# A change to a kernel

A Trainium2 kernel in raw Bass. Each change is traced through the code before it is run; then its result is given, and at the end why.

## The inputs

From the reference program:

~~~python
kernel_name = 'mk_xattn_seq_d4_seqx_r8_57d083'
~~~

The reference program's inputs, by name, type and shape:

~~~text
x: float32 [4, 256, 256]
ctx_2048: float32 [4, 256, 256]
mask_BxS2_bf1: bool [4, 256]
mask_Bx1xSxS2_ff0: float32 [4, 1, 256, 256]
L0_xattn_ln1_scale: float32 [256]
L0_xattn_ln1_offset: float32 [256]
L0_xattn_wq1: float32 [256, 2048]
L0_xattn_bq1: float32 [2048]
L0_xattn_wk1: float32 [256, 2048]
L0_xattn_bk1: float32 [2048]
L0_xattn_wv1: float32 [256, 2048]
L0_xattn_bv1: float32 [2048]
L0_xattn_wo1: float32 [2048, 256]
L0_xattn_bo1: float32 [256]
L0_xattn_bias_k1: float32 [1, 1, 16, 128]
L0_xattn_bias_v1: float32 [1, 1, 16, 128]
L0_xattn_ln2_scale: float32 [256]
L0_xattn_ln2_offset: float32 [256]
L0_xattn_wq2: float32 [256, 2048]
L0_xattn_bq2: float32 [2048]
L0_xattn_wk2: float32 [256, 2048]
L0_xattn_bk2: float32 [2048]
L0_xattn_wv2: float32 [256, 2048]
L0_xattn_bv2: float32 [2048]
L0_xattn_wo2: float32 [2048, 256]
L0_xattn_bo2: float32 [256]
L0_xattn_bias_k2: float32 [1, 1, 16, 128]
L0_xattn_bias_v2: float32 [1, 1, 16, 128]
L0_xattn_ln_mlp_scale: float32 [256]
L0_xattn_ln_mlp_offset: float32 [256]
L0_xattn_w_fc1: float32 [256, 1024]
L0_xattn_b_fc1: float32 [1024]
L0_xattn_w_fc2: float32 [1024, 256]
L0_xattn_b_fc2: float32 [256]
L1_xattn_ln1_w: float32 [256]
L1_xattn_ln1_b: float32 [256]
L1_xattn_ln2_w: float32 [256]
L1_xattn_ln2_b: float32 [256]
L1_xattn_maa_x: float32 [256]
L1_xattn_maa_w1: float32 [256, 160]
L1_xattn_maa_w2: float32 [5, 32, 256]
L1_xattn_maa_stack: float32 [5, 256]
L1_xattn_time_decay: float32 [256]
L1_xattn_decay_w1: float32 [256, 64]
L1_xattn_decay_w2: float32 [64, 256]
L1_xattn_faaaa: float32 [32, 8]
L1_xattn_Wr: float32 [256, 256]
L1_xattn_Wk: float32 [256, 256]
L1_xattn_Wv: float32 [256, 256]
L1_xattn_Wg: float32 [256, 256]
L1_xattn_Wo: float32 [256, 256]
L1_xattn_gn_w: float32 [256]
L1_xattn_gn_b: float32 [256]
L1_xattn_ffn_maa_k: float32 [256]
L1_xattn_ffn_maa_r: float32 [256]
L1_xattn_ffn_Wk: float32 [256, 256]
L1_xattn_ffn_Wr: float32 [256, 256]
L1_xattn_ffn_Wv: float32 [256, 256]
L2_xattn_Wq: float32 [256, 256]
L2_xattn_Wk: float32 [256, 256]
L2_xattn_Wv: float32 [256, 256]
L2_xattn_Wo: float32 [256, 256]
L2_xattn_ln_gamma: float32 [256]
L2_xattn_ln_beta: float32 [256]
L2_xattn_gate: float32 [1]
L3_xattn_Wq: float32 [256, 256]
L3_xattn_bq: float32 [256]
L3_xattn_Wk: float32 [256, 64]
L3_xattn_bk: float32 [64]
L3_xattn_Wv: float32 [256, 64]
L3_xattn_bv: float32 [64]
L3_xattn_Wo: float32 [256, 256]
L3_xattn_bo: float32 [256]
L3_xattn_gamma: float32 [256]
L3_xattn_beta: float32 [256]
~~~

## The kernel

This version passes the check below. Parts that the changes do not touch are left out, as marked.

~~~python
from contextlib import ExitStack
import numpy as np
import concourse.bass as bass
from concourse import mybir
F32 = mybir.dt.float32
F32R = mybir.dt.float32r
U8 = mybir.dt.uint8
ALU = mybir.AluOpType
ACT = mybir.ActivationFunctionType
AX = mybir.AxisListType
P = 128
B, S, D = 4, 256, 256
TOK = B * S
NT = TOK // P
# ... lines 15 to 18 left out
EPS0 = 1e-5
HALF = TOK // 2
BANK = 512
# ... lines 22 to 34 left out
class Chip:
    def __init__(self, nc, stack):
        self.nc = nc
        def sb(name, shape, dt=F32):
            return stack.enter_context(nc.sbuf_tensor(name, shape, dt))
        self.x = sb("x_rows", [P, NT, D])
        self.ctx = sb("ctx_rows", [P, NT, D])
        self.ident = sb("ident", [P, P])
        self.vecs = sb("vecs_T", [P, NC, NV])
        self.hvecs = sb("hvecs_T", [P, NHV])
        self.rows = sb("rows_bc", [P, len(ROWS), D])
        self.expo = sb("minus_half", [P, NT])
        self.psum = stack.enter_context(nc.psum_tensor("psum", [P, 8, BANK], F32))
        self.semaphores = []
# ... lines 49 to 54 stand in the diff
        self.nc.all_engine_barrier()
        self.semaphores = []
    def vec(self, name, c, i=0):
        r = VROWS[name] + i
        return self.vecs[:, c, r:r + 1]
# ... lines 60 to 71 stand in the diff
        return t[:, n % 2, (n // 2) * HALF:(n // 2 + 1) * HALF]
    def gpsimd(self, pool):
        for h in range(2):
            four = slice(4 * h, 4 * h + 4)
            pool.wait_ge(self.var_ok, h + 1)
            pool.tensor_tensor(self.rstd[:, four], self.ve[:, four], self.chip.expo[:, four], ALU.pow).then_inc(self.rstd_ok, 1)
        if self.hi is not None:
            for n in (0, 2):
                pool.wait_ge(self.hi_ok, n + 1)
                pool.tensor_tensor(self.piece(self.lo, n), self.full[:, n, :], self.piece(self.hi, n).bitcast(F32), ALU.subtract)
    def statistics(self, dve, h):
        if self.ready:
            dve.wait_ge(self.ready[0], self.ready[1] + 2 * h + 2)
        for j in range(4 * h, 4 * h + 4):
            dve.bn_stats(self.bn[:, j, :], self.rows[:, j, :]).then_inc(self.stats, 1)
        for j in range(4 * h, 4 * h + 4):
            dve.wait_ge(self.stats, j + 1)
            dve.bn_aggr(self.mv[:, j, :], self.bn[:, j, :]).then_inc(self.aggr, 1)
# ... lines 90 to 96 stand in the diff
        for n in range(4 if self.hi is not None else 0):
            dve.wait_ge(self.full_ok, n + 1)
            dve.tensor_copy(self.piece(self.hi, n), self.full[:, n, :]).then_inc(self.hi_ok, 1)
            if n % 2:
                dve.wait_ge(self.hi_ok, n + 1)
                dve.tensor_tensor(self.piece(self.lo, n), self.full[:, n, :], self.piece(self.hi, n).bitcast(F32), ALU.subtract)
    def tensor(self, pe):
        for n in range(4):
            half, c = n // 2, n % 2
            pe.wait_ge(self.normed, half * 4 + 4)
            for t in range(4):
                mm = pe.transpose(self.chip.psum[:, self.bank + n, t * P:(t + 1) * P], self.xn[:, half * 4 + t, c * P:(c + 1) * P], self.chip.ident[:, :])
            mm.then_inc(self.turned, 1)
    def scalar(self, act):
        for n in range(4):
            half, c = n // 2, n % 2
            src = self.chip.psum[:, self.bank + n, :]
            act.wait_ge(self.turned, n + 1)
            if self.hi is not None:
# ... lines 116 to 156 stand in the diff
HT = HALF // P
LOOPS = 4 * NQ
U = QUAD * HB
KW = S + 2
def layer0_orders():
    base = ("S0 S1 O0 S2 O1 V0 T0 V1 S3 V2 T1 S4 V3 Q0 T2 S5 Q1 K0 T3 S6 K1 A0 T4 A1 "
            "S7 T5 Q2 Q3 T6 K2 T7 K3 A2 A3").split()
    last = ("S0 S1 O0 S2 O1 V0 T0 V1 S3 V2 T1 S4 V3 T2 S5 T3 S6 A0 T4 "
            "S7 A1 T5 F0 F1 T6 F2 A2 F3 T7 P0 F4 F5 A3 F6 F7").split()
    def put(order, behind, *new):
        at = order.index(behind) + 1
# ... lines 168 to 189 left out
def stage_layer0(chip, d, raw, prefetch):
    nc, ps = chip.nc, chip.psum
# ... lines 192 to 205 left out
    with ExitStack() as st:
        sb = lambda n, s, t=F32: st.enter_context(nc.sbuf_tensor(f"a_{n}", s, t))
        sem = lambda n: chip.semaphore(f"a_{n}")
# ... lines 209 to 221 left out
        pb = sb("prob_bias", [P, 2, HT, H0])
# ... lines 223 to 226 left out
        pb_T = sb("prob_bias_T", [33, HALF])
        bn, mv, ve, rstd = sb("ln_bn", [P, HT, 6]), sb("ln_mean_var", [P, HT, 2]), sb("ln_var_eps", [P, HT]), sb("ln_rstd", [P, HT])
        ln_full = sb("ln_full", [P, NC, HALF])
        xn = chip.ctx
        u, UB = ln_full, NC
        w2b_hi, w2b_lo = (t[:, 0:2, :].rearrange("p c (f n) -> p (c f) n", n=D) for t in (v_hi, v_lo))
        ld = {n: sem(f"ld_w{n}") for n in 'qkvo'}
        split = {n: sem(f"w{n}_split") for n in 'qkvo'}
# ... lines 235 to 245 stand in the diff
        head = lambda i, h: NQ * (i % NQ) + h
        LN_NAMES = ['ln1', 'ln1', 'ln2', 'ln2', 'ln_mlp', 'ln_mlp']
# ... lines 248 to 264 left out
        with nc.Block() as block:
            @block.sync
            def _(sp):
                def weights(n, j):
                    if j:
                        sp.wait_ge(split[n], j)
                    if n == 'o' and (j - 1, 'B0') in USE:
                        sp.wait_ge(acc_full, USE[j - 1, 'B0'] + 1)
                    if j == LOOPS:
                        if n in 'qk':
                            src = d[L + 'w_fc1'].rearrange("(c p) n -> p c n", p=P)[:, :, 'qk'.index(n) * BANK:('qk'.index(n) + 1) * BANK]
                        else:
                            src = d[L + 'w_fc2'].rearrange("(f p) n -> p f n", p=P)[:, 'vo'.index(n) * 4:('vo'.index(n) + 1) * 4, :]
                    elif n == 'o':
                        src = d[f"{L}wo{att_of(j) + 1}"].rearrange("(h k) n -> k h n", k=K0)[:, QUAD * (j % NQ):QUAD * (j % NQ + 1), :]
                    else:
                        src = d[f"{L}w{n}{att_of(j) + 1}"].rearrange("(c p) n -> p c n", p=P)[:, :, BANK * (j % NQ):BANK * (j % NQ + 1)]
                    dst = raw[n][:, :, :]
                    if j == LOOPS and n == 'v':
                        dst = dst.rearrange("p c (f n) -> p (c f) n", n=D)
                    sp.dma_start(dst, src).then_inc(ld[n], 16)
                def rows(dst, name, h, done):
                    sp.dma_start(dst[:, h * HT:(h + 1) * HT, :], tiles_of(d[name])[:, h * HT:(h + 1) * HT, :]).then_inc(done, 16)
                rows(chip.ctx, 'ctx_2048', 0, ld_ctx[0])
                weights('k', 0)
                rows(chip.x, 'x', 0, ld_x[0])
                weights('q', 0)
                weights('v', 0)
                weights('o', 0)
                rows(chip.ctx, 'ctx_2048', 1, ld_ctx[1])
                rows(chip.x, 'x', 1, ld_x[1])
                for j in range(1, LOOPS + 1):
                    for n in 'qkvo':
                        weights(n, j)
                for n in 'qkvo':
                    sp.wait_ge(split[n], LOOPS + 1)
                prefetch(sp)
            @block.gpsimd
            def _(pool):
# ... lines 304 to 311 left out
                def cut(src, hi, lo, ends=None):
                    pool.tensor_tensor(hi, src, one[:, 0:1].unsqueeze(2).to_broadcast([P] + list(src.shape[1:])) if len(src.shape) == 3
                                       else one[:, 0:1].to_broadcast([P] + list(src.shape[1:])), ALU.mult).then_inc(rounded, 1)
                    cuts[0] += 1
                    pool.wait_ge(rounded, cuts[0])
                    lo_ = pool.tensor_tensor(lo, src, hi.bitcast(F32), ALU.subtract)
                    if ends is not None:
                        lo_.then_inc(ends, 1)
                def cut_half(n, j, c):
# ... lines 321 to 323 left out
                    hi, lo = (whi[n], wlo[n])
                    if n == 'o' and j == LOOPS:
                        pool.wait_ge(acc_full, USE[LOOPS - 1, 'A3'] + 1)
                        hi, lo = w2b_hi, w2b_lo
# ... lines 328 to 379 left out
                cut_half('o', LOOPS, 0)
                cut_half('o', LOOPS, 1)
# ... lines 382 to 387 stand in the diff
                    pe.matmul(out, l_hi, r_hi, start=first, stop=False)
                    pe.matmul(out, l_hi, r_lo, start=False, stop=False)
                    return pe.matmul(out, l_lo, r_hi, start=False, stop=last)
                def project(n, w, h, src_hi, src_lo, half):
                    cols = slice(half * HALF, (half + 1) * HALF)
# ... lines 393 to 398 left out
                for c in range(NC):
                    pe.transpose(ps[:, 2, c * NV:(c + 1) * NV], vraw[:, c * P:(c + 1) * P], chip.ident[0:NV, 0:NV])
# ... lines 401 to 403 left out
                for i in range(-1, LOOPS + 1):
                    for s in ORDER[i]:
                        k, m = s[0], int(s[1])
                        if (i, s) in USE:
                            n = USE[i, s]
                            if n >= NACC:
                                pe.wait_ge(acc_free, n - NACC + 1)
# ... lines 411 to 514 left out
            def _(act):
# ... lines 516 to 524 left out
                for i in range(-1, LOOPS + 1):
                    for s in act_order(ORDER[i]):
# ... lines 527 to 560 left out
                        elif k == 'V':
                            act.wait_ge(acc_full, n + 1)
                            act.activation(v_hi[:, m, :], acc(n), ACT.Copy).then_inc(acc_hi, 1)
# ... lines 564 to 567 left out
                        elif k == 'F':
                            j = m + (8 if i == LOOPS else 0)
                            act.wait_ge(acc_full, n + 1)
                            if j >= UB:
                                act.wait_ge(u_ok, j - UB + 1)
                            act.activation(u[:, j % UB, :], acc(n), ACT.Gelu, bias=bias1(m)).then_inc(acc_hi, 1)
            @block.vector
            def _(dve):
                dve.memset(k_hi[:, :, :, S:KW].bitcast(F32), 0.0)
                dve.memset(k_lo[:, :, :, S:KW].bitcast(F32), 0.0)
                dve.memset(dvm[:, :, :, :], 0.0).then_inc(bias_set, 1)
# ... lines 579 to 584 stand in the diff
                    dve.tensor_copy(chip.vecs[:, :, :], ps[:, 2, 0:NC * NV].rearrange("p (c v) -> p c v", c=NC)).then_inc(vec_ok, 1)
                    dve.wait_ge(vec_ok, 2)
# ... lines 587 to 612 left out
                for i in range(-1, LOOPS + 1):
                    e = event_of(i)
                    t0 = e % 2 * HT
                    for s in dve_order(ORDER[i]):
# ... lines 617 to 687 left out
                        elif k == 'B':
# ... lines 689 to 694 left out
                            if i % NQ:
                                dve.wait_ge(acc_free, USE[i - 1, 'B0'] + 1)
                            a = att_of(i)
                            dve.tensor_tensor(bvo[0:H0, a, :], bvo[0:H0, a, :], acc(n)[0:H0, 0:D], ALU.add).then_inc(acc_free, 1)
                        elif k == 'O':
                            rows = slice(half_of(i - 1) * HT + 2 * m, half_of(i - 1) * HT + 2 * m + 2)
                            dve.wait_ge(acc_full, n + 1)
                            dve.tensor_tensor(chip.x[:, rows, :], chip.x[:, rows, :], acc(n).rearrange("p (j n) -> p j n", j=2), ALU.add).then_inc(acc_free, 1)
                        elif k == 'F':
# ... lines 704 to 706 left out
                            dve.tensor_copy(dst[0], two(u[:, j % UB, :])).then_inc(acc_free, 1)
                            dve.wait_ge(acc_free, n + 1)
                            dve.tensor_tensor(dst[1], two(u[:, j % UB, :]), dst[0].bitcast(F32), ALU.subtract).then_inc(u_ok, 1)
                        elif k == 'G':
                            half = m // 2
                            rows = slice(half * HT + 2 * (m % 2), half * HT + 2 * (m % 2) + 2)
# ... lines 713 to 718 stand in the diff
NMIX = 5
KD = 64
L1_WEIGHTS = ['Wr', 'Wk', 'Wv', 'Wg', 'Wo', 'ffn_Wk', 'ffn_Wr', 'ffn_Wv']
R1 = S + 1
def layer1_memory(chip, st, d, raw):
    nc = chip.nc
    sb = lambda n, s: st.enter_context(nc.sbuf_tensor(f"r_{n}", s, F32))
    place = [raw[n][:, :, i * E1:(i + 1) * E1] for n in 'qkv' for i in range(2)] + [raw['o'][:, 2 * i:2 * i + 2, :] for i in range(2)]
    w = dict(zip(L1_WEIGHTS, place))
    m = {'w': w, 'maa_w1': sb("maa_w1", [P, NC, NMIX * KM]), 'maa_w2': sb("maa_w2", [P, E1]), 'maa_w2e': sb("maa_w2e", [KM, E1]),
         'decay_w1': sb("decay_w1", [P, NC, KD]), 'decay_w2': sb("decay_w2", [KD, E1]),
         's0': sb("s0", [P, NC, B, S1]), 'ld': chip.semaphore("ld_layer1")}
    ld = m['ld']
    count = [0]
    def load(sp):
# ... lines 734 to 742 left out
        go(m['decay_w2'][:, :], d['L1_xattn_decay_w2'])
        for n in L1_WEIGHTS:
# ... lines 745 to 751 stand in the diff
    with ExitStack() as st:
        sb = lambda n, s, t=F32: st.enter_context(nc.sbuf_tensor(f"mix_{n}", s, t))
        sem = lambda n: chip.semaphore(f"mix_{n}")
        sx = sb("shift", [P, NC, B, S])
        first = sb("first", [P, NC, B, S])
# ... lines 757 to 764 left out
        gather = sb("gather", [P, S1, P])
        centre = sb("centre", [P, P])
# ... lines 767 to 772 stand in the diff
        ruk, ru = first, mixed[:, 0]
        z = [mixed[:, 2], sx[:, :, :, :].rearrange("p c b s -> p c (b s)")]
        att, sq = scaled[:, 0], scaled[:, 1]
        dec = flat(first[0:KD, 0, :, :])
# ... lines 777 to 779 left out
        BANKS = {'low': (0, 1), 'mw': (4, 5, 6, 7), 'mk': (0, 1, 2, 3), 'logate': (4, 5), 'd1': (6, 7), 'mv': (4, 5, 0, 1), 'mr': (2, 3, 6, 7),
                 'pk': (4, 5, 0, 1), 'd2': (2, 3, 6, 7), 'mg': (0, 1, 4, 5), 'pv': (6, 7, 2, 3), 'pr': (4, 5, 6, 7), 'pg': (4, 5, 6, 7)}
        uses = [(what, n, 'dve' if what[0] == 'm' else 'act') for what in BANKS for n in range(len(BANKS[what]))]
        num = {u[:2]: i for i, u in enumerate(uses)}
        bank_of = lambda key: BANKS[key[0]][key[1]]
        turn = {'mw': 'mk', 'mv': 'mr'}
        issue = [key for u in uses if u[0] not in turn.values() for key in [u[:2]] + ([(turn[u[0]], u[1])] if u[0] in turn else [])]
        made = {key: i + 1 for i, key in enumerate(issue)}
        nth = lambda i: sum(u[2] == uses[i][2] for u in uses[:i + 1])
        last_read = lambda i: made[('d1', 1) if ORDER[i - 3] == 'w' else ('p' + ORDER[i - 3], 3)]
        full, act_free, dve_free, shifted, first_ok, low_ok, mix_dve, mix_pool, dec_ok, e_ok, th_ok = (
            sem(n) for n in ("full", "act_read", "dve_read", "shifted", "first_ok", "low_ok", "mixed_dve",
                             "mixed_pool", "dec_ok", "e_ok", "th_ok"))
        (mats, dmask_ok, spread_ok, gather_ok, gather_low, centre_ok, ones_ok, th_more, gate_ok, mats_zero, v_hi_ok, v_lo_ok, uk_ok, ruk_ok, v_full, kv_ok, s0_ok, st_ok, z_ok, g_full, ru_full, ru_v, att_ok,
         sq_ok, var_full, log_ok, rstd_ok, gn_ok, gated, o_full, ru_read, x_ok) = (
            sem(n) for n in ("mats", "dmask_ok", "spread_ok", "gather_ok", "gather_low", "centre_ok", "ones_ok", "th_more", "gate_ok", "first_zero", "v_hi_ok", "v_lo_ok", "uk_ok", "ruk_ok", "v_full", "kv_ok", "s0_ok",
                             "states_ok", "z_ok", "gathered", "ru_full", "ru_v", "gn_read", "squared", "var_full",
                             "log_ok", "rstd_ok", "normed", "gated", "out_full", "ru_read", "x_ok"))
        LATE = 2
# ... lines 799 to 805 stand in the diff
        bh = lambda n: slice(2 * (n % 2), 2 * (n % 2) + 2)
        kv_of = lambda c: ps[:, 2 * c:2 * c + 2, :].rearrange("p h n -> p (h n)")
        cm_first, cm_shifted, cm_mixed, k_full, relu_ok, kk_ok, r_full, tanh_ok, o2_full, t_ok = (
            chip.semaphore(f"cm_{n}") for n in ("first", "shifted", "mixed", "k_full", "relu_ok", "kk_ok", "r_full", "tanh_ok", "v_full", "t_ok"))
        sx2, xr = wT, first
        xk = rT[:, :, :].rearrange("p c (b s) -> p c b s", s=S)
# ... lines 812 to 814 left out
        two = lambda q: slice(2 * q, 2 * q + 2)
        def channel_mix_vector(dve):
            def mix(dst, name, h):
                for c in range(NC):
                    dve.wait_ge(cm_shifted, 2 * h + c + 1)
                    dve.scalar_tensor_tensor(dst[:, c, two(h), :], sx2[:, c, two(h), :], chip.vec(name, c), xe[:, c, two(h), 1:R1], ALU.mult, ALU.add).then_inc(cm_mixed, 1)
# ... lines 821 to 825 left out
            for h in range(2):
                dve.wait_ge(ln.turned_out, 2 * h + 2)
# ... lines 828 to 874 left out
        with nc.Block() as block:
            block.sync(prefetch)
            @block.tensor
            def _(pe):
                def begin(key):
                    n, bank = num[key], bank_of(key)
# ... lines 881 to 984 left out
                for t in range(NT):
# ... lines 986 to 994 left out
                ln.tensor(pe)
                channel_mix_tensor(pe)
# ... lines 997 to 1004 stand in the diff
                for h in range(2):
                    for c in range(NC):
                        dve.wait_ge(ln1.turned_out, NC * h + c + 1)
                        dve.tensor_tensor(sx[:, c, two(h), :], xe[:, c, two(h), 0:S], xe[:, c, two(h), 1:R1], ALU.subtract).then_inc(shifted, 1)
                    for c in range(NC):
                        dve.wait_ge(shifted, NC * h + c + 2)
                        dve.scalar_tensor_tensor(first[:, c, two(h), :], sx[:, c, two(h), :], chip.vec('L1_xattn_maa_x', c), xe[:, c, two(h), 1:R1], ALU.mult, ALU.add).then_inc(first_ok, 1)
                dve.tensor_reduce(dmask[:, :], chip.ident[:, :].rearrange("p (h e) -> p e h", e=S1), AX.X, ALU.add).then_inc(dmask_ok, 1)
# ... lines 1013 to 1016 left out
                dve.scalar_tensor_tensor(centre[:, :], same[:, :], -1.0 / S1, chip.ident[:, :], ALU.mult, ALU.add).then_inc(centre_ok, 1)
# ... lines 1018 to 1022 left out
                def scale(i, x, n):
                    c, h = ch(n)
                    dve.wait_ge(full, made['m' + x, n])
                    dve.scalar_tensor_tensor(batches(scaled[:, i % 2, c, half(n)]), batches(ps[:, bank_of(('m' + x, n)), :]),
                                             chip.vec('L1_xattn_maa_stack', c, MIX[x]), sx[:, c, bh(n), :], ALU.add, ALU.mult).then_inc(dve_free, 1)
# ... lines 1028 to 1041 left out
                for e in range(S1):
                    for c in range(NC):
                        dve.wait_ge(s0_ok, e * NC + c + 1)
                        later = batches(kv_of(c))[:, :, 1:S]
                        dve.tensor_tensor(later, kT[:, c, :, 1:S], later, ALU.mult).then_inc(kv_ok, 1)
# ... lines 1047 to 1049 left out
                        dve.tensor_tensor_scan(flat(state[:, e % 2, c, :, :]), flat(wT[:, c, :, :]), kv_of(c), 0.0, ALU.mult, ALU.add).then_inc(st_ok, 1)
                        if (e, c) == LAST:
# ... lines 1052 to 1054 left out
                            dve.tensor_tensor(z[e % 2][:, c, :], rT[:, c, :], flat(state[:, e % 2, c, :, :]), ALU.mult).then_inc(z_ok, 1)
                def norm(i):
                    n = SEQ[i]
                    dve.wait_ge(rstd_ok, i + 1)
                    dve.scalar_tensor_tensor(att[:, n // 2, half(n)], ps[:, 4 + n, :], chip.vec('L1_xattn_gn_w', n // 2), sq[:, n // 2, half(n)], ALU.mult, ALU.mult).then_inc(gn_ok, 1)
                def gate(i):
                    n = SEQ[i]
                    dve.wait_ge(gn_ok, i + 1)
# ... lines 1063 to 1068 stand in the diff
                        gate(i - 1)
                gate(3)
                dve.tensor_copy(xe[:, :, :, 0:1], chip.vecs[:, :, PREV:PREV + B].unsqueeze(3)).then_inc(cm_first, 1)
                for q in range(4):
                    dve.wait_ge(o_full, q + 1)
                    dve.scalar_tensor_tensor(chip.x[:, 2 * q:2 * q + 2, :], ps[:, q, :].rearrange("p (j n) -> p j n", j=2), 0.5,
                                             chip.x[:, 2 * q:2 * q + 2, :], ALU.mult, ALU.add).then_inc(x_ok, 1)
                    if q % 2:
                        ln.statistics(dve, q // 2)
                for h in range(2):
                    ln.normalise(dve, h)
                channel_mix_vector(dve)
            @block.gpsimd
            def _(pool):
                for t in (kT, vT, wT):
                    pool.memset(t[:, :, :, 0:1], 0.0).then_inc(mats_zero, 1)
# ... lines 1085 to 1091 stand in the diff
                pool.wait_ge(mats, 2)
                pool.affine_select(out=v, in_=v, compare_op=ALU.is_ge, fill=0.0, base=S1 - 1, pattern=[[S1, HP], [0, S1]], channel_multiplier=-1).then_inc(mats, 1)
                for i, x in enumerate(ORDER):
                    pool.wait_ge(dve_free, nth(num[('m' + x, 3)]))
                    if i >= 3:
                        pool.wait_ge(full, last_read(i))
                    pool.tensor_tensor(batches(mixed[:, i % 3, 1, :]), batches(scaled[:, i % 2, 1, :]), cur(1), ALU.add).then_inc(mix_pool, 1)
                pool.wait_ge(act_free, nth(num['pr', 3]))
                for e in range(S1):
                    if e >= 2:
                        pool.wait_ge(g_full, e - 1)
                    for c in range(NC):
                        if (e, c) == LAST:
                            continue
                        pool.wait_ge(st_ok, e * NC + c + 1)
                        pool.tensor_tensor(z[e % 2][:, c, :], rT[:, c, :], flat(state[:, e % 2, c, :, :]), ALU.mult).then_inc(z_ok, 1)
                    if e == 0:
                        for c in range(NC):
                            pool.wait_ge(uk_ok, c + 1)
                            pool.tensor_tensor(flat(ruk[:, c, :, :]), rT[:, c, :], flat(ruk[:, c, :, :]), ALU.mult).then_inc(ruk_ok, 1)
                    if e in (2, 5):
                        for n in (0, 1) if e == 2 else (2, 3):
                            pool.wait_ge(th_more, n + 1)
                            pool.wait_ge(act_free, nth(num['pg', n]))
                            pool.tensor_tensor(gT[:, n // 2, half(n)], tanh_of(n), gT[:, n // 2, half(n)], ALU.mult).then_inc(gate_ok, 1)
                    if e in (3, 4):
# ... lines 1118 to 1123 stand in the diff
                def first_states(e, c):
                    act.wait_ge(v_full, 4 * e + 2 * c + 2)
                    act.activation(batches(kv_of(c))[:, :, 0:1], m['s0'][:, c, :, e:e + 1], ACT.Copy).then_inc(s0_ok, 1)
                ln1.scalar(act)
                act.wait_ge(ones_ok, 1)
                for i, (what, n, reader) in enumerate(uses):
# ... lines 1130 to 1138 left out
                    if what == 'pg':
                        act.activation(tanh_of(n), src, ACT.Tanh, scale=0.5).then_inc(th_ok, 1)
                        act.activation(gT[:, c, half(n)], src, ACT.Copy).then_inc(act_free, 1)
# ... lines 1142 to 1187 left out
class Small:
    def __init__(self, heads, kv_heads, width, scale, passes):
        self.H, self.KV, self.W, self.scale, self.passes = heads, kv_heads, width, scale, passes
        self.R = 32 // width
        self.G = heads // 4
        self.kv_cols = kv_heads * width
        self.per_chunk = P // (4 * width)
        self.KC = max(1, self.kv_cols // P)
        self.KR = min(P, self.kv_cols)
SMALL = {2: Small(16, 16, 16, 16 ** -0.5, 2), 3: Small(32, 8, 8, 1.0 / float(np.sqrt(np.float32(8.0))), 1)}
# ... lines 1198 to 1215 left out
def last_layers_orders():
# ... lines 1217 to 1248 left out
    bank, earlier, held, ring = {}, {}, {}, 0
    for kind, p in pe:
        if kind != 'S':
            if kind == 'F' and p in opening:
                b = opening.index(p) % 8
            else:
                b = 4 + ring % 4
# ... lines 1256 to 1262 stand in the diff
        while maxima <= min(n, HEADS - 1):
            dve.append(('max', maxima))
            maxima += 1
    for kind, p in pe:
# ... lines 1267 to 1302 left out
def layers_2_and_3(chip, d, out):
    nc, ps = chip.nc, chip.psum
# ... lines 1305 to 1308 left out
        for kind, p in order:
# ... lines 1310 to 1313 left out
    with ExitStack() as st:
        sb = lambda n, s, t=F32: st.enter_context(nc.sbuf_tensor(n, s, t))
        sem = lambda n: chip.semaphore(f"t_{n}")
# ... lines 1317 to 1326 left out
        SC, PT = 7, 8
        sc, m, pT = sb("scores", [P, SC, 2, S]), sb("neg_max", [P, SC, 2]), sb("prob_T", [P, PT, BANK])
        rec = sb("inv_total", [P, 2, 16])
        bn, mv, ve, rstd = sb("fin_bn", [P, NT, 6]), sb("fin_mean_var", [P, NT, 2]), sb("fin_var_eps", [P, NT]), sb("fin_rstd", [P, NT])
# ... lines 1331 to 1336 left out
        att, att_T = aT[:, 0, 0:HALF].rearrange("p (u n) -> p u n", u=2), aT[:, 1, 0:HALF]
        y = aT[:, :, HALF:TOK].rearrange("p a (t n) -> p a t n", t=2)
# ... lines 1339 to 1342 left out
        weight = lambda l, n: w2[:, 'qkvo'.index(n)] if l == 2 else w3[n]
        ld = {n: sem(f"ld_{n}") for n in ('q2', 'k2', 'v2', 'o2', 'mask2', 'gate', 'q3', 'k3', 'v3', 'o3', 'bk3', 'bv3', 'mask3')}
        f_full, act_free, dve_free, hi_ok = sem("piece_full"), sem("piece_read_act"), sem("piece_read_dve"), sem("hi_ok")
        s_full, s_read, shifted, act_shifted, turned, exp_ok, a_done, kept = (
            sem(n) for n in ("scores_full", "scores_read", "shifted", "shifted_act", "turned", "exp_ok", "sums_done", "sums_kept"))
        zeroed, placed, scaled, ones, bo_ok, mask_ok, mask_steps, gate_ok, inv_ok, bias_ok = (
            sem(n) for n in ("zeroed", "placed", "scaled", "ones", "bo_ok", "mask_ok", "mask_steps", "gate_ok", "inv_ok", "bias_ok"))
# ... lines 1350 to 1356 stand in the diff
        t_bank = lambda i: ps[:, bank_of['T', i], :]
        a_bank = lambda n: ps[:, bank_of['A', n], 0:S]
        rows = lambda j: slice(32 * j, 32 * j + 32)
# ... lines 1360 to 1366 left out
        R = ROWS.index('L3_xattn_gamma')
        def normed(eng, b, u):
            j = 2 * b + u
            eng.wait_ge(rstd_ok, b + 1)
            eng.tensor_scalar(y[:, b % 2, u, :], chip.x[:, j, :], mv[:, j, 0:1], rstd[:, j:j + 1], ALU.subtract, ALU.mult).then_inc(y_ok, 1)
        def scale_norm(eng, b):
            eng.wait_ge(y_ok, 2 * b + 2)
            eng.tensor_tensor(y[:, b % 2, :, :], y[:, b % 2, :, :], chip.rows[:, R:R + 1, :].to_broadcast([P, 2, D]), ALU.mult).then_inc(z_ok, 1)
        def offset_norm(eng, b):
            eng.wait_ge(z_ok, b + 1)
            eng.tensor_tensor(chip.x[:, 2 * b:2 * b + 2, :], y[:, b % 2, :, :], chip.rows[:, R + 1:R + 2, :].to_broadcast([P, 2, D]), ALU.add).then_inc(o_ok, 1)
        with nc.Block() as block:
            @block.sync
            def _(sp):
                def whole(dst, name, what):
                    sp.dma_start(dst, d[name].rearrange("(c p) n -> p c n", p=P)).then_inc(ld[what], 16)
                whole(w2[:, 0], 'L2_xattn_Wq_T', 'q2')
                whole(w2[:, 1], 'L2_xattn_Wk_T', 'k2')
                sp.dma_start(mask8, d['mask_BxS2_bf1'].rearrange("(a b) s -> a (b s)", a=1).to_broadcast([P, B * S])).then_inc(ld['mask2'], 16)
                sp.dma_start(gate[:, :], d['L2_xattn_gate'].rearrange("(a n) -> a n", a=1).to_broadcast([P, 1])).then_inc(ld['gate'], 16)
                whole(w2[:, 2], 'L2_xattn_Wv_T', 'v2')
                whole(w2[:, 3], 'L2_xattn_Wo_T', 'o2')
                for n in 'kqvo':
                    whole(w3[n][:, :, :], f'L3_xattn_W{n}', f'{n}3')
                sp.dma_start(bk3[:, :], d['L3_xattn_bk'].rearrange("(n a) -> n a", a=1)).then_inc(ld['bk3'], 16)
                sp.dma_start(bv3[:, :], d['L3_xattn_bv'].rearrange("(a n) -> a n", a=1).to_broadcast([P, SMALL[3].kv_cols])).then_inc(ld['bv3'], 16)
                made(sp, ('CT', 1, 1))
                sp.wait_ge(ln.normed, NT)
                sp.dma_start(mask3[:, :, :], d['mask_Bx1xSxS2_ff0'].rearrange("b a (u p) t -> p (b a u) t", p=P)).then_inc(ld['mask3'], 16)
                for b in range(B):
                    sp.wait_ge(o_ok, b + 1)
                    sp.dma_start(tiles_of(out)[:, 2 * b:2 * b + 2, :], chip.x[:, 2 * b:2 * b + 2, :]).then_inc(stored, 16)
                sp.wait_ge(stored, 16 * B)
            @block.tensor
            def _(pe):
# ... lines 1402 to 1415 left out
                def piece(p):
                    kind, bank = p[0], ps[:, bank_of['F', p], :]
                    bank_read(('F', p))
                    if kind in ('XT2', 'CT', 'AT'):
                        _, h, c = p
# ... lines 1421 to 1430 left out
                    elif kind == 'Q':
                        _, l, h, c = p
# ... lines 1433 to 1436 left out
                    elif kind == 'K':
                        _, l, h, c = p
                        landed(pe, [('AT' if l == 2 else 'CT', h, k) for k in range(NC)])
                        mm = project(p, aT if l == 2 else cT)
                    elif kind == 'V':
                        _, l, h, n = p
                        pe.wait_ge(ld[f'v{l}'], 16)
                        landed(pe, [('AT' if l == 2 else 'CT', h, k) for k in range(NC)])
                        tiles, cols = (2, D) if l == 2 else (4, SMALL[3].kv_cols)
# ... lines 1446 to 1450 left out
                    elif kind in ('SQ', 'SK'):
                        _, l, h, g = p
# ... lines 1453 to 1467 left out
                    elif kind == 'OT':
                        _, l, b, u, q = p
# ... lines 1470 to 1472 left out
                    elif kind == 'OB':
                        _, l, b = p
# ... lines 1475 to 1478 left out
                    else:
                        _, l, b = p
# ... lines 1481 to 1539 left out
            def _(act):
                def evict(p):
# ... lines 1542 to 1555 left out
                    else:
                        _, l, h, c = p
# ... lines 1558 to 1599 left out
            def _(dve):
                inverses = [0]
                def evict(p):
                    kind, src = p[0], ps[:, bank_of['F', p], :]
                    if kind in 'QK':
                        _, l, h, c = p
                        r = P if kind == 'Q' else SMALL[l].KR
                        hi, lo = (x[0:r, c, :] for x in ((q_hi, q_lo) if kind == 'Q' else (k_hi, k_lo)))
# ... lines 1608 to 1619 left out
                    elif kind == 'V':
                        _, l, h, n = p
# ... lines 1622 to 1628 left out
                    elif kind == 'OT':
                        _, l, b, u, q = p
                        W = SMALL[l].W
# ... lines 1632 to 1637 left out
                    else:
                        _, l, b = p
# ... lines 1640 to 1669 left out
                def moments(b):
                    landed(dve, [('OP', 3, b)])
                    for j in (2 * b, 2 * b + 1):
                        dve.bn_stats(bn[:, j, :], chip.x[:, j, :]).then_inc(stats, 1)
                    for j in (2 * b, 2 * b + 1):
                        dve.wait_ge(stats, j + 1)
                        dve.bn_aggr(mv[:, j, :], bn[:, j, :]).then_inc(aggr, 1)
                    dve.wait_ge(aggr, 2 * b + 2)
                    dve.tensor_scalar(ve[:, 2 * b:2 * b + 2], mv[:, 2 * b:2 * b + 2, 1], 1e-6, None, ALU.add).then_inc(var_ok, 1)
# ... lines 1679 to 1683 left out
                for kind, what in dve_order:
                    if kind == 'E':
# ... lines 1686 to 1693 stand in the diff
                        make_mask()
                    elif kind == 'moments':
                        moments(what)
                    else:
                        final(what)
            @block.gpsimd
            def _(pool):
                ident = lambda n, k, W: chip.ident[:, 0:n * k * W].rearrange("p (g j w) -> p g j w", g=n, w=W)
# ... lines 1702 to 1705 left out
                def choose2():
                    pool.wait_ge(zeroed, zeros[0])
                    for r in range(2):
                        for g in range(2):
                            pool.tensor_copy(selq[2][:, r % 2, g, :, r, :], ident(2, 4, 16)[:, g]).then_inc(placed, 1)
                            pool.tensor_copy(selk[2][:, 0, g, :, r, :], ident(2, 4, 16)[:, g]).then_inc(placed, 1)
                def choose_keys(r):
                    pool.wait_ge(zeroed, zeros[0])
                    for j in range(4):
                        pool.tensor_copy(selk[3][:, r // 2, :, j, r, :], ident(8, 1, 8)[:, :, 0]).then_inc(placed, 1)
# ... lines 1716 to 1719 left out
                def set_ones(l, h):
                    W = SMALL[l].W
# ... lines 1722 to 1731 left out
                def extras(i):
# ... lines 1733 to 1757 left out
                    for b in range(B):
# ... lines 1759 to 1766 left out
                            scale_norm(pool, b)
                        if b < B - 1 and i == position['OP', 3, b] + 13:
# ... lines 1769 to 1775 stand in the diff
                        pool.wait_ge(s_read, i + 1)
                        pool.tensor_tensor(sc[:, i % SC, :, :], sc[:, i % SC, :, :],
# ... lines 1778 to 1780 left out
def build(nc, d, out):
    with ExitStack() as stack:
        chip = Chip(nc, stack)
        with ExitStack() as l01:
            raw = {n: l01.enter_context(nc.sbuf_tensor(f"w{n}_raw", [P, QUAD, D] if n == 'o' else [P, NC, BANK], F32)) for n in 'qkvo'}
# ... lines 1786 to 1788 left out
            ld_ctx = chip.semaphore("ld_ctx_again")
            def context_again(sp):
                sp.dma_start(chip.ctx[:, 0:HT, :], tiles_of(d['ctx_2048'])[:, 0:HT, :]).then_inc(ld_ctx, 16)
                sp.wait_ge(ld_ctx, 16)
            with ExitStack() as l1:
                sb = lambda n, s: l1.enter_context(nc.sbuf_tensor(n, s, F32))
                xe = sb("xn_T", [P, NC, B, R1])
                def ln_l1(i):
                    return lambda stack, **place: LayerNorm(chip, stack, f"ln_r{i}", chip.x, lambda c: chip.vec(f'L1_xattn_ln{i}_w', c),
                                                            lambda c: chip.vec(f'L1_xattn_ln{i}_b', c), EPS0,
                                                            plain=lambda c, half: xe[:, c, 2 * half:2 * half + 2, 1:R1], **place)
                with ExitStack() as seq:
                    sq = lambda n, s: seq.enter_context(nc.sbuf_tensor(n, s, F32))
# ... lines 1802 to 1808 stand in the diff
_DIRECT += [f'L1_xattn_{n}' for n in ('maa_w1', 'maa_w2', 'decay_w1', 'decay_w2')]
_DIRECT += ['mask_BxS2_bf1', 'mask_Bx1xSxS2_ff0', 'L2_xattn_gate', 'L3_xattn_bk', 'L3_xattn_bv'] + [f'L3_xattn_W{n}' for n in 'qkvo']
# ... lines 1811 to 1831 left out
~~~

## The check

Each version is built for the chip and then run in the instruction-level simulator with its race detector on. The run must end, and the outputs must be finite and agree with the reference within bounds. A version can fail by a data race, a semaphore race, a deadlock, NaN or inf, wrong values, a read of memory that it has not written, or a refusal by the build. The simulator fills memory that was never written with NaN and refuses most reads of bytes that still belong to an earlier tile.

## Change 1, to the kernel above

~~~diff
--- before.py
+++ after.py
@@ -49,6 +49,10 @@
     def semaphore(self, name):
         self.semaphores.append(self.nc.alloc_semaphore(name))
         return self.semaphores[-1]
+    def moments(self, which):
+        place = self.rows[:, ('x', 'ctx').index(which), :]
+        by_tile = lambda a, b, k: place[:, a:b].rearrange("p (t k) -> p t k", k=k)
+        return by_tile(0, 2 * NT, 2), place[:, 2 * NT:3 * NT], place[:, 3 * NT:4 * NT], by_tile(4 * NT, 10 * NT, 6)
     def renew_semaphores(self):
         self.nc.all_engine_barrier()
         self.nc.clear_and_free_semaphores(self.semaphores)
@@ -60,12 +64,16 @@
 def tiles_of(dram):
     return dram.rearrange("b (u p) d -> p (b u) d", p=P)
 class LayerNorm:
-    def __init__(self, chip, stack, tag, rows, scale_of, offset_of, eps, hi=None, lo=None, plain=None, bank=0, room=None):
+    def __init__(self, chip, stack, tag, rows, scale_of, offset_of, eps, hi=None, lo=None, plain=None, bank=0, room=None, moments=None):
         sb = lambda n, s: stack.enter_context(chip.nc.sbuf_tensor(f"{tag}_{n}", s, F32))
         self.tag, self.chip, self.rows, self.scale_of, self.offset_of, self.eps = tag, chip, rows, scale_of, offset_of, float(eps)
         self.hi, self.lo, self.plain, self.bank, self.ready = hi, lo, plain, bank, None
         self.xn, self.full = room if room else (sb("normed", [P, NT, D]), sb("full", [P, 4, BANK]) if hi is not None else None)
-        self.bn, self.mv, self.ve, self.rstd = sb("bn", [P, NT, 6]), sb("mean_var", [P, NT, 2]), sb("var_eps", [P, NT]), sb("rstd", [P, NT])
+        self.moments = moments
+        if moments:
+            self.mv, self.ve, self.rstd, self.bn = moments
+        else:
+            self.bn, self.mv, self.ve, self.rstd = sb("bn", [P, NT, 6]), sb("mean_var", [P, NT, 2]), sb("var_eps", [P, NT]), sb("rstd", [P, NT])
         self.stats, self.aggr, self.var_ok, self.rstd_ok, self.normed, self.turned, self.full_ok, self.hi_ok, self.turned_out = (
             chip.semaphore(f"{tag}_{n}") for n in ("stats", "aggr", "var_ok", "rstd_ok", "normed", "turned", "full_ok", "hi_ok", "turned_out"))
     def piece(self, t, n):
@@ -90,7 +98,8 @@
         dve.wait_ge(self.aggr, 4 * h + 4)
         dve.tensor_scalar(self.ve[:, 4 * h:4 * h + 4], self.mv[:, 4 * h:4 * h + 4, 1], self.eps, None, ALU.add).then_inc(self.var_ok, 1)
     def normalise(self, dve, h):
-        dve.wait_ge(self.rstd_ok, h + 1)
+        if not self.moments:
+            dve.wait_ge(self.rstd_ok, h + 1)
         for j in range(4 * h, 4 * h + 4):
             dve.tensor_scalar(self.xn[:, j, :], self.rows[:, j, :], self.mv[:, j, 0:1], self.rstd[:, j:j + 1], ALU.subtract, ALU.mult).then_inc(self.normed, 1)
     def cut(self, dve):
@@ -116,41 +125,6 @@
                 act.activation(self.full[:, n, :], src, ACT.Identity, scale=self.scale_of(c), bias=self.offset_of(c)).then_inc(self.full_ok, 1)
             else:
                 act.activation(self.plain(c, half), src.rearrange("p (b s) -> p b s", b=2), ACT.Identity, scale=self.scale_of(c), bias=self.offset_of(c)).then_inc(self.turned_out, 1)
-def run_layernorm(chip, ln, prefetch=None, turns=(), vector_then=None, scalar_then=None):
-    ps = chip.psum
-    t_full, t_read = chip.semaphore(f"{ln.tag}_also_turned"), chip.semaphore(f"{ln.tag}_also_read")
-    jobs = [(rows, out, n) for rows, out in turns for n in range(4)]
-    bank = lambda k: ps[:, (4 + k) % 8, :]
-    with chip.nc.Block() as block:
-        if prefetch:
-            block.sync(prefetch)
-        block.gpsimd(ln.gpsimd)
-        @block.tensor
-        def _(pe):
-            for k, (rows, _out, n) in enumerate(jobs):
-                for t in range(4):
-                    mm = pe.transpose(bank(k)[:, t * P:(t + 1) * P], rows[:, (n % 2) * 4 + t, (n // 2) * P:(n // 2 + 1) * P], chip.ident[:, :])
-                mm.then_inc(t_full, 1)
-            if jobs:
-                pe.wait_ge(t_read, len(jobs))
-            ln.tensor(pe)
-        @block.scalar
-        def _(act):
-            for k, (_rows, out, n) in enumerate(jobs):
-                act.wait_ge(t_full, k + 1)
-                act.activation(out[:, n // 2, (n % 2) * HALF:(n % 2 + 1) * HALF], bank(k), ACT.Copy).then_inc(t_read, 1)
-            ln.scalar(act)
-            if scalar_then:
-                scalar_then(act)
-        @block.vector
-        def _(dve):
-            ln.statistics(dve, 0)
-            ln.statistics(dve, 1)
-            ln.normalise(dve, 0)
-            ln.normalise(dve, 1)
-            ln.cut(dve)
-            if vector_then:
-                vector_then(dve)
 QUAD = 4
 NQ = H0 // QUAD
 HB = B // 2
@@ -235,11 +209,11 @@
         ld_x, ld_ctx = [sem(f"ld_x{h}") for h in range(2)], [sem(f"ld_ctx{h}") for h in range(2)]
         (ld_vec, ld_rows, ident_zero, ident_ok, vec_turned, vec_ok, setup, rounded, q_rounded, k_rounded, kcols, kcols_cut, bias_set,
          acc_full, acc_hi, acc_free, s_done, s_max, s_exp, s_sum, s_norm, t_done, t_hi, t_free,
-         ln_stat, ln_aggr, ln_var, ln_rstd, ln_norm, ln_hi, h_ok, b2_ok, u_ok) = (
+         ln_stat, ln_aggr, ln_var, ln_rstd, ln_norm, ln_hi, h_ok, b2_ok, u_ok, next_stat, next_aggr, next_var) = (
             sem(n) for n in ("ld_vec", "ld_rows", "ident_zero", "ident_ok", "vec_turned", "vec_ok", "setup", "w_rounded", "wq_rounded", "wk_rounded",
                              "bias_k_cols", "bias_k_cut", "bias_set", "acc_full", "acc_hi", "acc_free", "scores_done", "max_done", "exp_done", "inv_done", "norm_done",
                              "turned", "turned_hi", "turned_free", "ln_stats", "ln_aggr", "ln_var_ok", "ln_rstd_ok", "ln_rows_ok", "ln_hi_ok", "h_ok",
-                             "b2_added", "u_ok"))
+                             "b2_added", "u_ok", "next_stats", "next_aggr", "next_var_ok"))
         R = NHV // 2
         vraw, hraw = ln_full[0:NV, 0, 0:D], ln_full[0:R, 1, 0:2 * K0].rearrange("r (t k) -> r t k", t=2)
         hv = lambda a, k: chip.hvecs[:, a * 5 * H0 + k * H0:a * 5 * H0 + (k + 1) * H0]
@@ -382,6 +356,10 @@
                 rstd_of(5)
                 h_low(5)
                 add_b2(5)
+                _, next_ve, next_rstd, _ = chip.moments('x')
+                for k, tiles in enumerate((slice(0, HT + 2), slice(HT + 2, NT))):
+                    pool.wait_ge(next_var, k + 1)
+                    pool.tensor_tensor(next_rstd[:, tiles], next_ve[:, tiles], chip.expo[:, tiles], ALU.pow)
             @block.tensor
             def _(pe):
                 def three(out, l_hi, l_lo, r_hi, r_lo, first, last):
@@ -579,6 +557,16 @@
                 dve.memset(bvo[0:32, :, :], 0.0)
                 dve.memset(pb_T[0:32, :], 0.0)
                 dve.memset(pb_T[32:33, :], 1.0)
+                def moments_ahead(n, first, last):
+                    dve.wait_ge(acc_free, n + 1)
+                    next_mv, next_ve, _, next_bn = chip.moments('x')
+                    for j in range(first, last):
+                        dve.bn_stats(next_bn[:, j, :], chip.x[:, j, :]).then_inc(next_stat, 1)
+                    for j in range(first, last):
+                        dve.wait_ge(next_stat, j + 1)
+                        dve.bn_aggr(next_mv[:, j, :], next_bn[:, j, :]).then_inc(next_aggr, 1)
+                    dve.wait_ge(next_aggr, last)
+                    dve.tensor_scalar(next_ve[:, first:last], next_mv[:, first:last, 1], EPS0, None, ALU.add).then_inc(next_var, 1)
                 def columns():
                     dve.wait_ge(vec_turned, 1)
                     dve.tensor_copy(chip.hvecs[:, :], ps[:, 4, 0:NHV]).then_inc(vec_ok, 1)
@@ -713,6 +701,10 @@
                             dve.wait_ge(acc_full, n + 1)
                             dve.wait_ge(b2_ok, half + 1)
                             dve.tensor_tensor(chip.x[:, rows, :], chip.x[:, rows, :], acc(n).rearrange("p (j n) -> p j n", j=2), ALU.add).then_inc(acc_free, 1)
+                            if m == 2:
+                                moments_ahead(n, 0, HT + 2)
+                            if m == 3:
+                                moments_ahead(n, HT + 2, NT)
 E1 = 256
 H1, S1 = 32, 8
 KM = 32
@@ -745,7 +737,7 @@
             go(w[n][:, :, :], d[f'L1_xattn_{n}_T'].rearrange("(c p) n -> p c n", p=P))
         sp.wait_ge(ld, count[0])
     return m, load
-def stage_layer1(chip, m, xe, kT, vT, rT, wT, gT, make_ln, prefetch):
+def stage_layer1(chip, m, xe, kT, vT, rT, wT, gT, make_ln, prefetch, ld_ctx):
     nc, ps = chip.nc, chip.psum
     w = m['w']
     HP = P // S1
@@ -767,6 +759,7 @@
         v_hi, v_lo = sb("v_hi", [P, NC, B, R1 + 1], F32R), sb("v_lo", [P, NC, B, R1 + 1], F32R)
         state = sb("state", [P, 2, NC, B, S])
         epsc, one = sb("eps", [P, 1]), sb("one", [P, 1])
+        next_stat, next_aggr, next_var = sem("next_stats"), sem("next_aggr"), sem("next_var_ok")
         cur = lambda c: xe[:, c, :, 1:R1]
         flat = lambda ap: ap.rearrange("p b s -> p (b s)")
         batches = lambda ap: ap.rearrange("p (b s) -> p b s", s=S)
@@ -799,7 +792,7 @@
         LAST = (S1 - 1, NC - 1)
         SEQ = (0, 2, 1, 3)
         room = (mixed[:, 1].rearrange("p c (t n) -> p (c t) n", n=D), None)
-        ln1, ln = make_ln(1)(st, bank=4, room=room), make_ln(2)(st, bank=4, room=room)
+        ln1, ln = make_ln(1)(st, bank=4, room=room, moments=chip.moments('x')), make_ln(2)(st, bank=4, room=room)
         ln.ready = (x_ok, 0)
         ch = lambda n: (n // 2, n % 2)
         half = lambda n: slice((n % 2) * HALF, (n % 2 + 1) * HALF)
@@ -997,8 +990,6 @@
             @block.vector
             def _(dve):
                 for h in range(2):
-                    ln1.statistics(dve, h)
-                for h in range(2):
                     ln1.normalise(dve, h)
                 dve.tensor_copy(xe[:, :, :, 0:1], chip.vecs[:, :, PREV + B:PREV + 2 * B].unsqueeze(3)).then_inc(shifted, 1)
                 dve.wait_ge(shifted, 1)
@@ -1063,6 +1054,15 @@
                     dve.wait_ge(gate_ok, 4)
                     dve.scalar_tensor_tensor(z[0][:, n // 2, half(n)], att[:, n // 2, half(n)], chip.vec('L1_xattn_gn_b', n // 2), gT[:, n // 2, half(n)],
                                              ALU.add, ALU.mult).then_inc(gated, 1)
+                next_mv, next_ve, _, next_bn = chip.moments('ctx')
+                dve.wait_ge(ld_ctx, 16)
+                for j in range(NT):
+                    dve.bn_stats(next_bn[:, j, :], chip.ctx[:, j, :]).then_inc(next_stat, 1)
+                for j in range(NT):
+                    dve.wait_ge(next_stat, j + 1)
+                    dve.bn_aggr(next_mv[:, j, :], next_bn[:, j, :]).then_inc(next_aggr, 1)
+                dve.wait_ge(next_aggr, NT)
+                dve.tensor_scalar(next_ve[:, :], next_mv[:, :, 1], EPS0, None, ALU.add).then_inc(next_var, 1)
                 for i in range(4):
                     norm(i)
                     if i:
@@ -1085,7 +1085,6 @@
                 pool.memset(epsc[:, :], EPS0)
                 pool.memset(one[:, :], 1.0).then_inc(ones_ok, 1)
                 pool.memset(same[:, :], 1.0).then_inc(mats, 1)
-                ln1.gpsimd(pool)
                 v = same[:, :].rearrange("p (h e) -> p h e", e=S1)
                 pool.wait_ge(mats, 1)
                 pool.affine_select(out=v, in_=v, compare_op=ALU.is_ge, fill=0.0, base=0, pattern=[[-S1, HP], [0, S1]], channel_multiplier=1).then_inc(mats, 1)
@@ -1118,6 +1117,9 @@
                         c = e - 3
                         pool.wait_ge(ru_read, 4)
                         pool.tensor_tensor(batches(att[:, c, :]), batches(ru[:, c, :]), vT[:, c, :, 1:R1], ALU.mult).then_inc(ru_v, 1)
+                _, next_ve, next_rstd, _ = chip.moments('ctx')
+                pool.wait_ge(next_var, 1)
+                pool.tensor_tensor(next_rstd[:, :], next_ve[:, :], chip.expo[:, :], ALU.pow)
                 ln.gpsimd(pool)
             @block.scalar
             def _(act):
@@ -1256,7 +1258,7 @@
                 ring += 1
             bank[kind, p], earlier[kind, p] = b, held.get(b)
             held[b] = (kind, p)
-    act, dve = [], [('statistics', 0), ('statistics', 1), ('normalise', 0)]
+    act, dve = [], [('normalise', 0)]
     maxima, at = 0, -1
     def max_to(n):
         nonlocal maxima
@@ -1350,7 +1352,7 @@
         stats, aggr, var_ok, rstd_ok, y_ok, z_ok, o_ok, stored = (
             sem(f"fin_{n}") for n in ("stats", "aggr", "var_ok", "rstd_ok", "y_ok", "z_ok", "o_ok", "stored"))
         ln = LayerNorm(chip, st, "ln_ctx", chip.ctx, lambda c: chip.vec('L2_xattn_ln_gamma', c), lambda c: chip.vec('L2_xattn_ln_beta', c),
-                       EPS0, room=(pT[:, 0:4, :].rearrange("p k (u n) -> p (k u) n", u=2), None))
+                       EPS0, room=(pT[:, 0:4, :].rearrange("p k (u n) -> p (k u) n", u=2), None), moments=chip.moments('ctx'))
         PLACED = {(2, 'SQ'): 8, (2, 'SK'): 8, (3, 'SK'): 8 + 16, (3, 'SQ'): 8 + 32}
         hc = lambda h: slice(h * HALF, (h + 1) * HALF)
         s_bank = lambda i: ps[:, i % 4, :]
@@ -1686,8 +1688,6 @@
                         evict(what)
                     elif kind == 'max':
                         maximum(what)
-                    elif kind == 'statistics':
-                        ln.statistics(dve, what)
                     elif kind == 'normalise':
                         ln.normalise(dve, what)
                     elif kind == 'mask':
@@ -1769,7 +1769,6 @@
                             offset_norm(pool, b)
                 clear(spare[0][:, 0:768].bitcast(F32))
                 choose2()
-                ln.gpsimd(pool)
                 set_ones(2, 0).then_inc(ones, 1)
                 for i in range(HEADS):
                     if not on_scalar(i):
@@ -1802,7 +1801,7 @@
                     kT, vT = sq("k_T", [P, NC, B, R1]), sq("v_T", [P, NC, B, R1])
                     wT = sq("w_T", [P, NC, B, S])
                     rT, gT = sq("r_T", [P, NC, TOK]), sq("g_T", [P, NC, TOK])
-                    stage_layer1(chip, m, xe, kT, vT, rT, wT, gT, ln_l1, context_again)
+                    stage_layer1(chip, m, xe, kT, vT, rT, wT, gT, ln_l1, context_again, ld_ctx)
         chip.renew_semaphores()
         layers_2_and_3(chip, d, out)
 _DIRECT = ['x', 'ctx_2048'] + [f'L0_xattn_w{n}{a}' for a in (1, 2) for n in 'qkvo'] + ['L0_xattn_w_fc1', 'L0_xattn_w_fc2']
~~~

### Trace

1. The hunks in order.
- `Chip.moments` returns four views of `chip.rows[:, 0, :]` for 'x' or `chip.rows[:, 1, :]` for 'ctx'.
- `LayerNorm` accepts those views instead of allocating, and `normalise` then drops its `rstd_ok` wait. `run_layernorm` is deleted.
- Layer 0 gains semaphores `next_stat`, `next_aggr`, `next_var`, two Pool pows, the DVE helper `moments_ahead`, and calls to it after G2 and G3.
- `stage_layer1` gains `ld_ctx` and three semaphores. `ln1` takes the 'x' views, and its statistics and `ln1.gpsimd` are removed. DVE statistics of `chip.ctx` and a Pool pow are added.
- Layers 2 and 3 lose the statistics entries and `ln.gpsimd`, and `ln` takes the 'ctx' views. The call passes `ld_ctx`.

2. Shapes of the views, with NT = 8 and D = 256. mv is columns 0:16 as [P,8,2], ve is 16:24, rstd is 24:32, and bn is 32:80 as [P,8,6]. They are disjoint and 80 is below 256. The return order mv, ve, rstd, bn matches `self.mv, self.ve, self.rstd, self.bn = moments`. Slicing a rearranged view with an integer already occurs in `ident(8, 1, 8)[:, :, 0]`. The attribute `self.moments` is on LayerNorm, which has no method of that name. The local `def moments(b)` in the last stage does not hide `chip.moments`.

3. Does every tile of x have its final value when its statistics run? G rows are `half * HT + 2 * (m % 2)` with HT = 4: G0 0:2, G1 2:4, G2 4:6, G3 6:8. After G2 the helper reads tiles 0..5, and after G3 tiles 6 and 7. It begins with `dve.wait_ge(acc_free, n + 1)`, where n is the use number of the G just issued. The printed B, O, F and G branches all increment `acc_free` from DVE, and PE's own ring wait `n - NACC + 1` treats it as a count in use order. The count n + 1 therefore includes G2 and the earlier G0 and G1. The skill page on VectorE warns that its DRAIN does not make a same-engine read-after-write safe, and this wait is what supplies the semaphore. The Pool bias addition to x is ordered by `dve.wait_ge(b2_ok, half + 1)`, which is 2 for m = 2.

4. Counts in layer 0. The first call makes `next_stat` 1..6, each aggregate waits j + 1, `next_aggr` reaches 6, and the wait is for last = 6. `next_var` becomes 1. The second call has j = 6, 7 with waits 7 and 8, then aggregate 8, and `next_var` becomes 2. Pool waits 1 for columns 0:6 and 2 for 6:8. `slice(0, HT + 2)` and `slice(HT + 2, NT)` agree with the DVE calls. Only one engine increments each semaphore.

5. Can Pool block DVE in layer 0? The new Pool waits follow `add_b2(5)`, the last thing that G2 and G3 need from Pool through `b2_ok`. DVE waits for no later Pool event, so no cycle exists.

6. Is row 0 still being read when bn lands there? If `add_b2` reads row 0, its read belongs to the operations that raise `b2_ok` to 2, and DVE passed that wait before its first bn write. The DMA that loaded the rows has to have landed before that addition read them. An earlier reader such as a bias addition of attention is also behind those late events.

7. Are rows 0 and 1 needed later? The last stage reads rows `R` and `R + 1` with `R = ROWS.index('L3_xattn_gamma')`. The list ROWS is in left-out lines, so whether R exceeds 1 cannot be read here. Layer 0 does use row constants, such as the second MLP bias, with two attentions before it, which is consistent with layer 0 rows at the front. Nothing printed shows a later read of row 0 or 1. This stays an open point.

8. Who writes mv and rstd before `ln1.normalise`? DVE and Pool write them in the layer 0 block. The pows have no increment, but the consumer is in another block; `renew_semaphores` does `all_engine_barrier()`, though the lines between the two stages are left out. The deleted `LayerNorm.gpsimd` use pattern with an unmarked final `lo` subtraction relied on the same block boundary. No printed line lets a stage 1 reader start inside the layer 0 block. `chip.expo` is [P, NT], and Pool pow with SBUF operands is the operation already used.

9. Waits lost with `ln1.gpsimd` and the old `rstd_ok` wait: DVE no longer learns indirectly that Pool did `mats_zero` and the `same` memset. `same` carries `mats` and the constants carry `ones_ok`, which ACT waits for. The memset of column 0 carries `mats_zero`. DVE's first work reads x, row 0 and `xe`, with `shifted` and `turned_out` waits kept. The DVE lines before `centre` are left out, but separate semaphores exist for each product.

10. The ctx statistics. `context_again` reloads tiles 0..3 and increments `ld_ctx` by 16, and DVE waits for 16, the full count that the skill page on DMA requires. Tiles 4..7 were formerly read in the last stage with no reload, so they hold ctx already. bn counts 1..8, aggregates 1..8, `wait_ge(next_aggr, NT)`, then `next_var` 1. Pool waits 1, and then `ln.gpsimd` waits `var_ok`, which DVE raises only later. The DVE statistics need only the DMA, so nothing circles. The views are row 1, which does not overlap row 0 used by `ln1`. `block.sync(prefetch)` issues the load without waiting on DVE.

11. Last stage. `renew_semaphores()` is printed immediately before `layers_2_and_3`, so its barrier orders the ctx pow and the DVE mv write before `normalise`. `LayerNorm` still increments `normed`, which SP waits for as NT = 8. The indirect order from Pool's `clear` and `choose2` to DVE disappears; those operations increment `placed`, and `PLACED` thresholds are defined for their readers. The branch for 'statistics' is removed together with its two list entries, so the final `else` never receives one. `run_layernorm` has no printed caller.

12. Weighing. No stale read, miscount or cycle appears in the printed lines, and space shrinks. The riskiest new access is the read of just-updated x, closed by the `acc_free` wait. What remains is the unseen order of ROWS, which could give wrong values in the final norm. The forecast is that the version passes.

Verdict before the run: it passes the check (chance of passing: 83 in 100).

### Result

The version passed the check. It also gave the right result on a Trainium2 chip.

## Why change 1 passed

A near version failed with a data race:

~~~text
RaceCondition: Single-core race (core 0)
READ(x_rows) without proper synchronization with prior op WRITE(x_rows) which is DVE instruction #883, but this READ is only synchronized with DVE instructions through #882.
Prior Instruction I-9638 : DVE TensorTensor wait:S[a_b2_added]>=2 out=[dt.float32@x_rows_set+1024:[[2048, 128], [1, 512]]] in=[dt.float32@x_rows_set+1024:[[2048, 128], [1, 512]], dt.float32@psum_set+512:[[4096, 128], [1, 512]]] op=AluOpType.add  update:S[a_acc_free]++1
Current Instruction I-9643 : DVE BNStats out=[dt.float32@rows_bc_set+56:[[1536, 128], [1, 6]]] in=[dt.float32@x_rows_set+1024:[[2048, 128], [1, 256]]]  update:S[a_next_stats]++1
~~~

From that version to this one:

~~~diff
--- before.py
+++ after.py
@@ -558,5 +558,6 @@
                 dve.memset(pb_T[0:32, :], 0.0)
                 dve.memset(pb_T[32:33, :], 1.0)
-                def moments_ahead(first, last):
+                def moments_ahead(n, first, last):
+                    dve.wait_ge(acc_free, n + 1)
                     next_mv, next_ve, _, next_bn = chip.moments('x')
                     for j in range(first, last):
@@ -702,7 +703,7 @@
                             dve.tensor_tensor(chip.x[:, rows, :], chip.x[:, rows, :], acc(n).rearrange("p (j n) -> p j n", j=2), ALU.add).then_inc(acc_free, 1)
                             if m == 2:
-                                moments_ahead(0, HT + 2)
+                                moments_ahead(n, 0, HT + 2)
                             if m == 3:
-                                moments_ahead(HT + 2, NT)
+                                moments_ahead(n, HT + 2, NT)
 E1 = 256
 H1, S1 = 32, 8
~~~

The easiest place to break is the first read of freshly updated rows. G2 writes tiles 4 and 5 of `chip.x`, and `moments_ahead(n, 0, HT + 2)` reads tiles 0 to 5 on the same engine. The helper opens with `dve.wait_ge(acc_free, n + 1)`, and G2 raises `acc_free`, so every tile is complete before `bn_stats`. G3 and tiles 6 and 7 have the same shape.

The near version lacked that wait. Its message pairs I-9638, the G2 addition at `x_rows` offset 1024 (tile 4), with I-9643, the `BNStats` that reads tile 4 and writes `rows_bc` offset 56 = 32 + 4 * 6. The read was synchronized only through DVE #882, and the write is #883. Having both on one queue did not count as order.

The deciding rule comes from the message, and the VectorE skill page agrees that a same-engine read-after-write needs a semaphore. That page also measured one intervening DVE op as enough; four statistics stand between I-9638 and I-9643. After G3 the first statistic follows directly. The near version on a chip: not run.

Between engines inside the blocks, `b2_ok` >= 2 precedes the statistics of x, the `next_var` waits put each of the three pows behind its variances, and `ld_ctx` at 16 covers the ctx reload.

The trace in hindsight. Step 3 decided it: it found the `acc_free` wait and named the hazard that the near version hit.

Step 8, "relied on the same block boundary": the `lo` subtraction runs only under `if self.hi is not None`, and the printed maker of `ln1` passes no `hi`, so it never ran there.

Step 11, "those operations increment `placed`": `choose2` does, but it first waits on `zeroed` for the clears.

Step 6 (the body of `add_b2`), step 7 (ROWS), step 8 (lines between the stages) and step 9 (DVE lines before `centre`) rested on left-out lines. The pass settles the open doubt of step 7: reusing rows 0 and 1 damages no output. The message's row pitch of 1536 gives six rows of 256.

To carry over. When statistics are moved right behind the last in-place update on the same Vector queue, check that a wait that covers that update, or an explicit drain, stands before the first read, since queue order alone is refused by the checker.
